# A change to a kernel

A Trainium2 kernel in Tile for eight cores. Each change is traced through the code before it is run; then its result is given, and at the end why.

## The reference

~~~python
import numpy as np
import jax
import jax.numpy as jnp
def _softmax(x, axis=-1):
    return jax.nn.softmax(x, axis=axis)
def _gelu(x):
    return jax.nn.gelu(x, approximate=True)
def _silu(x):
    return jax.nn.silu(x)
def _sigmoid(x):
    return jax.nn.sigmoid(x)
def _layernorm(x, axis=-1, eps=1e-05):
    m = jnp.mean(x, axis=axis, keepdims=True)
    v = jnp.var(x, axis=axis, keepdims=True)
    return (x - m) / jnp.sqrt(v + eps)
def _scatter_add(tgt, idx, src, axis=0):
    return tgt.at[idx].add(src)
def _segment_sum(src, seg, n):
    return jax.ops.segment_sum(src, seg, n)
kernel_name = 'mk_seq_preln_d1_jaxref_r8_8ba3ef'
def setup_float32(seed: int=0):
    np.random.seed(seed)
    _w = jnp.asarray
    def _L0_attn_setup():
        import jax, jax.numpy as jnp
        import numpy as np
        B, S, IN_DIM, D_MODEL, NUM_HEADS = (4, 256, 128, 128, 16)
        HEAD_DIM = D_MODEL // NUM_HEADS
        CAUSAL = True
        NEG = -9000000000000000.0
        def _xavier(key, shape):
            fan_out, fan_in = shape
            limit = (6.0 / (fan_in + fan_out)) ** 0.5
            return jax.random.uniform(key, shape, jnp.float32, -limit, limit)
        key = jax.random.key(0)
        ks = jax.random.split(key, 5)
        x = jax.random.normal(ks[0], (B, S, IN_DIM), jnp.float32)
        Wq = _xavier(ks[1], (D_MODEL, IN_DIM))
        Wk = _xavier(ks[2], (D_MODEL, IN_DIM))
        Wv = _xavier(ks[3], (D_MODEL, IN_DIM))
        Wo = _xavier(ks[4], (D_MODEL, D_MODEL))
        bq = jnp.zeros((D_MODEL,), jnp.float32)
        bk = jnp.zeros((D_MODEL,), jnp.float32)
        bv = jnp.zeros((D_MODEL,), jnp.float32)
        bo = jnp.zeros((D_MODEL,), jnp.float32)
        return {'x': x, 'Wq': Wq, 'bq': bq, 'Wk': Wk, 'bk': bk, 'Wv': Wv, 'bv': bv, 'Wo': Wo, 'bo': bo}
    _L0_attn_in = _L0_attn_setup()
    def _L0_ffn_setup():
        import jax, jax.numpy as jnp
        import numpy as np
        D_MODEL, FF_DIM = (128, 256)
        N_SHARED, N_ROUTED, TOP_K = (1, 8, 2)
        BATCH, SEQ = (2, 256)
        key = jax.random.key(0)
        ks = jax.random.split(key, 8)
        init = lambda k, shape: jax.random.normal(k, shape, jnp.float32) * 0.02
        x = jax.random.normal(ks[0], (BATCH, SEQ, D_MODEL), jnp.float32)
        Wg = init(ks[1], (D_MODEL, N_ROUTED))
        Ws1 = init(ks[2], (D_MODEL, FF_DIM))
        Ws3 = init(ks[3], (D_MODEL, FF_DIM))
        Ws2 = init(ks[4], (FF_DIM, D_MODEL))
        We1 = init(ks[5], (N_ROUTED, D_MODEL, FF_DIM))
        We3 = init(ks[6], (N_ROUTED, D_MODEL, FF_DIM))
        We2 = init(ks[7], (N_ROUTED, FF_DIM, D_MODEL))
        return {'x': x, 'Wg': Wg, 'Ws1': Ws1, 'Ws3': Ws3, 'Ws2': Ws2, 'We1': We1, 'We3': We3, 'We2': We2}
    _L0_ffn_in = _L0_ffn_setup()
    _d = {'L0_attn_x': _L0_attn_in['x'], 'L0_attn_Wq': _L0_attn_in['Wq'], 'L0_attn_bq': _L0_attn_in['bq'], 'L0_attn_Wk': _L0_attn_in['Wk'], 'L0_attn_bk': _L0_attn_in['bk'], 'L0_attn_Wv': _L0_attn_in['Wv'], 'L0_attn_bv': _L0_attn_in['bv'], 'L0_attn_Wo': _L0_attn_in['Wo'], 'L0_attn_bo': _L0_attn_in['bo'], 'L0_ffn_Wg': _L0_ffn_in['Wg'], 'L0_ffn_Ws1': _L0_ffn_in['Ws1'], 'L0_ffn_Ws3': _L0_ffn_in['Ws3'], 'L0_ffn_Ws2': _L0_ffn_in['Ws2'], 'L0_ffn_We1': _L0_ffn_in['We1'], 'L0_ffn_We3': _L0_ffn_in['We3'], 'L0_ffn_We2': _L0_ffn_in['We2']}
    _x0 = _d['L0_attn_x']
    _d['L0_attn_x'] = jax.random.normal(jax.random.fold_in(jax.random.key(0), 1), (4, 1024, 128), dtype=_x0.dtype)
    del _x0
    return _d
def reference_float32(L0_attn_x, L0_attn_Wq, L0_attn_bq, L0_attn_Wk, L0_attn_bk, L0_attn_Wv, L0_attn_bv, L0_attn_Wo, L0_attn_bo, L0_ffn_Wg, L0_ffn_Ws1, L0_ffn_Ws3, L0_ffn_Ws2, L0_ffn_We1, L0_ffn_We3, L0_ffn_We2):
    def _L0_attn_ref(x, Wq, bq, Wk, bk, Wv, bv, Wo, bo):
        import jax, jax.numpy as jnp
        import numpy as np
        B, S, IN_DIM, D_MODEL, NUM_HEADS = (4, 256, 128, 128, 16)
        HEAD_DIM = D_MODEL // NUM_HEADS
        CAUSAL = True
        NEG = -9000000000000000.0
        def _xavier(key, shape):
            fan_out, fan_in = shape
            limit = (6.0 / (fan_in + fan_out)) ** 0.5
            return jax.random.uniform(key, shape, jnp.float32, -limit, limit)
        batch, seq, _ = x.shape
        q = x @ Wq.T + bq
        k = x @ Wk.T + bk
        v = x @ Wv.T + bv
        def split(t):
            return t.reshape(batch, seq, NUM_HEADS, HEAD_DIM).transpose(0, 2, 1, 3)
        q, k, v = (split(q), split(k), split(v))
        scores = jnp.einsum('bhqd,bhkd->bhqk', q, k) / jnp.sqrt(jnp.float32(HEAD_DIM))
        if CAUSAL:
            mask = jnp.tril(jnp.ones((seq, seq), bool))
            scores = jnp.where(mask, scores, jnp.float32(NEG))
        attn = jax.nn.softmax(scores, axis=-1)
        out = jnp.einsum('bhqk,bhkd->bhqd', attn, v)
        out = out.transpose(0, 2, 1, 3).reshape(batch, seq, D_MODEL)
        return out @ Wo.T + bo
    def _L0_ffn_ref(x, Wg, Ws1, Ws3, Ws2, We1, We3, We2):
        import jax, jax.numpy as jnp
        import numpy as np
        D_MODEL, FF_DIM = (128, 256)
        N_SHARED, N_ROUTED, TOP_K = (1, 8, 2)
        BATCH, SEQ = (2, 256)
        B, S, d = x.shape
        E = Wg.shape[1]
        xf = x.reshape(-1, d)
        T = xf.shape[0]
        gates = jax.nn.sigmoid(xf @ Wg)
        vals, idx = jax.lax.top_k(gates, TOP_K)
        vals = vals / vals.sum(axis=-1, keepdims=True)
        w = jnp.zeros((T, E), x.dtype).at[jnp.arange(T)[:, None], idx].add(vals)
        shared = jax.nn.silu(xf @ Ws1) * (xf @ Ws3) @ Ws2
        h = jax.nn.silu(jnp.einsum('td,edf->tef', xf, We1)) * jnp.einsum('td,edf->tef', xf, We3)
        routed = jnp.einsum('tef,efd,te->td', h, We2, w)
        out = (shared + routed) / (N_SHARED + TOP_K)
        return out.reshape(B, S, d)
    x = L0_attn_x
    x = x + _L0_attn_ref(_layernorm(x, axis=-1), L0_attn_Wq, L0_attn_bq, L0_attn_Wk, L0_attn_bk, L0_attn_Wv, L0_attn_bv, L0_attn_Wo, L0_attn_bo)
    x = x + _L0_ffn_ref(_layernorm(x, axis=-1), L0_ffn_Wg, L0_ffn_Ws1, L0_ffn_Ws3, L0_ffn_Ws2, L0_ffn_We1, L0_ffn_We3, L0_ffn_We2)
    return x
_drawn_inputs = setup_float32
def setup_float32(seed=0):
    import zlib
    import numpy as np
    out = dict(_drawn_inputs(seed))
    spreads = {'L0_attn_bq': (0.0, 0.664),
     'L0_attn_bk': (0.0, 0.8),
     'L0_attn_bv': (0.0, 0.1),
     'L0_attn_bo': (0.0, 0.1)}
    factors = {'L0_ffn_Wg': 8.0,
     'L0_ffn_Ws1': 8.0,
     'L0_ffn_Ws3': 8.0,
     'L0_ffn_Ws2': 8.0,
     'L0_ffn_We1': 8.0,
     'L0_ffn_We3': 8.0,
     'L0_ffn_We2': 8.0}
    for name, (base, spread) in spreads.items():
        noise = np.random.default_rng([zlib.crc32(name.encode()), seed]).standard_normal(out[name].shape)
        drawn = base * np.exp(spread * noise) if base else spread * noise
        out[name] = jnp.asarray(drawn.astype(out[name].dtype))
    for name, factor in factors.items():
        out[name] = (out[name] * factor).astype(out[name].dtype)
    return out
def setup_inputs():
    return {k: jnp.asarray(v).astype(jnp.bfloat16) for k, v in setup_float32(0).items()}
def reference(**inputs):
    out = reference_float32(**{k: v.astype(jnp.float32) for k, v in inputs.items()})
    return jax.tree.map(lambda v: v.astype(jnp.bfloat16), out)
~~~

## The kernel

This version passes the check below.

~~~python
from contextlib import ExitStack
import ml_dtypes
import numpy as np
from concourse import bass, mybir
BF = mybir.dt.bfloat16
FH = mybir.dt.float16
F32 = mybir.dt.float32
ACT = mybir.ActivationFunctionType
ALU = mybir.AluOpType
ENG = mybir.EngineType
EPS = 1e-5
H, NS = 16, 4
MASKED = -60000.0
SCALE = 1.0 / float(np.sqrt(8.0))
def input_shard_spec():
    return {"L0_attn_x": (("core_a", "core_b"), None, None)}
def kernel(tc, ins, outs):
    nc = tc.nc
    out = outs[0]
    x = ins["L0_attn_x"]
    par = nc.gpsimd.partition_id() & 1
    par_pe = {}
    k = np.arange(128)[:, None]
    i = np.arange(64)[None, :]
    masks = np.stack([np.where(k <= 2 * i + p, 0.0, MASKED) for p in range(2)], 0).astype(np.float16)
    mask_d = nc.inline_tensor(masks, name="causal_masks")
    hm = np.zeros((128, H, 128), np.float16)
    for h in range(H):
        hm[8 * h : 8 * h + 8, h, :] = 1.0
    hm_d = nc.inline_tensor(hm, name="head_masks")
    eyes = np.stack([np.eye(128, dtype=ml_dtypes.bfloat16).view(np.float16), np.eye(128, dtype=np.float16)], 1)
    id_d = nc.inline_tensor(eyes, name="idents_bf_fh")
    sel = np.zeros((8, 8, 128), np.float16)
    for e in range(8):
        sel[e, e, :] = 1.0
    sel_d = nc.inline_tensor(sel, name="expert_sel")
    with ExitStack() as st:
        cp = st.enter_context(tc.sbuf_pool(name="const", bufs=1))
        wk = st.enter_context(tc.sbuf_pool(name="work", bufs=2))
        pp = st.enter_context(tc.sbuf_pool(name="probs", bufs=8))
        sm = st.enter_context(tc.sbuf_pool(name="small", bufs=4))
        psS = st.enter_context(tc.psum_pool(name="psS", bufs=2))
        psA = st.enter_context(tc.psum_pool(name="psA", bufs=1))
        tl = st.enter_context(tc.sbuf_pool(name="tail", bufs=8))
        x4 = st.enter_context(tc.sbuf_pool(name="x2", bufs=NS))
        psH = st.enter_context(tc.psum_pool(name="psH", bufs=2))
        x_sb = cp.tile([128, 8, 128], BF, name="x_sb")
        xv = x[0].rearrange("(s p) d -> p s d", p=128)
        idents = cp.tile([128, 2, 128], FH, name="idents")
        ident, idh = idents[:, 0, :].bitcast(BF), idents[:, 1, :]
        wraw = cp.tile([128, 4, 128], BF, name="wraw")
        bqk = cp.tile([128, 2], BF, name="bqk")
        hmask = cp.tile([128, H, 128], FH, name="hmask")
        bvo = cp.tile([128, 2, 128], BF, name="bvo")
        cmask = cp.tile([128, 64], FH, name="cmask")
        xq = cp.tile([128, NS, 128], BF, name="xq")
        wg = cp.tile([128, 8], BF, name="wg")
        esel = cp.tile([8, 8, 128], FH, name="esel")
        w1 = cp.tile([128, 9, 256], BF, name="w1")
        w3 = cp.tile([128, 9, 256], BF, name="w3")
        w2 = cp.tile([128, 9, 2, 128], BF, name="w2")
        def attn_in(nm):
            return ins["L0_attn_" + nm]
        def ffn_in(nm):
            return ins["L0_ffn_" + nm]
        nc.sync.dma_start(out=x_sb[:, 0:2, :], in_=xv[:, 0:2, :])
        nc.scalar.dma_start(out=idents[:], in_=id_d[:, :, :])
        nc.sync.dma_start(out=wraw[:, 0, :], in_=attn_in("Wq")[:, :])
        nc.scalar.dma_start(out=wraw[:, 1, :], in_=attn_in("Wk")[:, :])
        nc.sync.dma_start(out=hmask[:, 0:8, :], in_=hm_d[:, 0:8, :])
        nc.sync.dma_start(out=bqk[:, 0:1], in_=attn_in("bq")[:, None])
        nc.sync.dma_start(out=bqk[:, 1:2], in_=attn_in("bk")[:, None])
        nc.gpsimd.dma_start(out=cmask[:], in_=mask_d[bass.ds(par, 1), :, :].rearrange("o k i -> (o k) i"))
        nc.sync.dma_start(out=x_sb[:, 2:4, :], in_=xv[:, 2:4, :])
        nc.sync.dma_start(out=wraw[:, 2, :], in_=attn_in("Wv")[:, :])
        nc.sync.dma_start(out=bvo[:, 0, :], in_=attn_in("bv")[None, :].to_broadcast([128, 128]))
        nc.sync.dma_start(out=hmask[:, 8:16, :], in_=hm_d[:, 8:16, :])
        nc.sync.dma_start(out=x_sb[:, 4:8, :], in_=xv[:, 4:8, :])
        nc.sync.dma_start(out=wraw[:, 3, :], in_=attn_in("Wo")[:, :])
        nc.sync.dma_start(out=bvo[:, 1, :], in_=attn_in("bo")[None, :].to_broadcast([128, 128]))
        nc.gpsimd.dma_start(
            out=xq[:], in_=x[0].rearrange("(j p t) d -> p j t d", p=128, t=2)[:, :, bass.ds(par, 1), :].rearrange("p j t d -> p j (t d)")
        )
        nc.sync.dma_start(out=wg[:], in_=ffn_in("Wg")[:, :])
        nc.sync.dma_start(out=esel[:], in_=sel_d[:, :, :])
        nc.sync.dma_start(out=w1[:, 8, :], in_=ffn_in("Ws1")[:, :])
        nc.sync.dma_start(out=w3[:, 8, :], in_=ffn_in("Ws3")[:, :])
        nc.sync.dma_start(out=w2[:, 8], in_=ffn_in("Ws2").rearrange("(c f) d -> f c d", f=128))
        nc.sync.dma_start(out=w1[:, 0:8, :], in_=ffn_in("We1").rearrange("e d f -> d e f"))
        nc.sync.dma_start(out=w3[:, 0:8, :], in_=ffn_in("We3").rearrange("e d f -> d e f"))
        for c in range(2):
            nc.sync.dma_start(out=w2[:, 0:8, c, :], in_=ffn_in("We2").rearrange("e (c f) d -> c f e d", f=128)[c])
        nhalf = cp.tile([128, 8], F32, name="nhalf")
        vaug = cp.tile([128, 8, H, 9], BF, name="vaug")
        bqkf = cp.tile([128, 2], F32, name="bqkf")
        idf = cp.tile([128, 128], F32, name="idf")
        wT = cp.tile([128, 3, 128], BF, name="wT")
        woT = cp.tile([128, 128], F32, name="woT")
        epst = cp.tile([128, 1], F32, name="epst")
        xn = cp.tile([128, 8, 128], FH, name="xn")
        xT = cp.tile([128, 8, 128], FH, name="xT")
        kT = cp.tile([128, 8, 128], FH, name="kT")
        qm = [cp.tile([128, H, 128], FH, name=f"qm{j}") for j in range(NS)]
        mv = cp.tile([128, 8, 2], F32, name="mv")
        rstd = cp.tile([128, 8], F32, name="rstd")
        xb = cp.tile([128, NS, 128], F32, name="xb")
        osb = [cp.tile([128, 128], BF, name=f"osb{j}") for j in range(NS)]
        every = [cp.tile([128, 8, 128], BF, name=f"every{j}") for j in range(NS)]
        xTq = xT[:].rearrange("p s t -> p (s t)").rearrange("p (j i t) -> p j i t", j=NS, t=2)
        sched = tc.manual_schedule(engines={ENG.PE, ENG.Activation, ENG.DVE, ENG.Pool})
        st.enter_context(sched)
        qs = {}
        def bn(src, mvt):
            stt = sm.tile([128, 6], F32, name="bnst")
            nc.vector.bn_stats(stt[:], src)
            nc.vector.bn_aggr(mvt, stt[:])
        def p_stats(j):
            stt = sm.tile([128, 2, 6], F32, name="bnst2")
            for n in range(2):
                nc.vector.bn_stats(stt[:, n, :], x_sb[:, 2 * j + n, :])
            for n in range(2):
                nc.vector.bn_aggr(mv[:, 2 * j + n, :], stt[:, n, :])
        def p_rstd_pool(j):
            sl = slice(2 * j, 2 * j + 2)
            ve = sm.tile([128, 2], F32, name="ve")
            nc.vector.tensor_scalar_add(ve[:], mv[:, sl, 1], EPS)
            nc.gpsimd.tensor_tensor(rstd[:, sl], ve[:], nhalf[:, 0:2], ALU.pow)
        def p_xn(j, eng):
            for s in (2 * j, 2 * j + 1):
                eng.tensor_scalar(xn[:, s, :], x_sb[:, s, :], mv[:, s, 0:1], rstd[:, s : s + 1], ALU.subtract, ALU.mult)
        def p_xT_mm(j):
            pt = psH.tile([128, 2, 128], FH, tag="hg", name="pt")
            for s in (2 * j, 2 * j + 1):
                nc.tensor.transpose(pt[:, s - 2 * j, :], xn[:, s, :], idh)
            return pt
        def p_xT_cp(j, pt):
            nc.vector.tensor_copy(xT[:, 2 * j : 2 * j + 2, :], pt[:])
        def p_qk_mm(j):
            pk = psH.tile([128, 512], F32, tag="hg", name="pk")
            nc.tensor.matmul(pk[:, 0:128], wT[:, 0, :], xTq[:, j, :, bass.ds(par_pe[0], 1)], start=True, stop=True)
            nc.tensor.matmul(pk[:, 256:512], wT[:, 1, :], xT[:, 2 * j : 2 * j + 2, :], start=True, stop=True)
            return pk
        def p_qk_cp(j, pk):
            q = wk.tile([128, 128], FH, name="q")
            qs[j] = q
            nc.vector.tensor_scalar_add(q[:], pk[:, 0:128], bqkf[:, 0:1])
            kp = pk[:, 256:512].rearrange("p (s t) -> p s t", s=2)
            kt = kT[:, 2 * j : 2 * j + 2, :]
            if j < 2:
                nc.scalar.activation(kt, kp, ACT.Identity, bias=bqkf[:, 1:2])
            else:
                nc.vector.tensor_scalar_add(kt, kp, bqkf[:, 1:2])
        def p_qm(j, eng, h0, n):
            eng.tensor_tensor(qm[j][:, h0 : h0 + n, :], qs[j][:].unsqueeze(1).to_broadcast([128, n, 128]), hmask[:, h0 : h0 + n, :], ALU.mult)
        def p_v_mm(j):
            pv_ = psH.tile([128, 2, 128], F32, tag="hg", name="pvp")
            for s in (2 * j, 2 * j + 1):
                nc.tensor.matmul(pv_[:, s - 2 * j, :], xT[:, s, :], wT[:, 2, :], start=True, stop=True)
            return pv_
        def p_v_cp(j, pv_):
            for s in (2 * j, 2 * j + 1):
                nc.vector.tensor_tensor(
                    vaug[:, s, :, 0:8],
                    pv_[:, s - 2 * j, :].rearrange("p (h d) -> p h d", h=H),
                    bvo[:, 0, :].rearrange("p (h d) -> p h d", h=H),
                    ALU.add,
                )
        def p_wT_mm(n):
            pw = psH.tile([128, 128], BF, tag="hg", name="pw")
            nc.tensor.transpose(pw[:], wraw[:, n, :], ident)
            return pw
        def p_wT_cp(n, pw):
            nc.vector.tensor_copy(woT[:] if n == 3 else wT[:, n, :], pw[:])
        units = []
        for j in range(NS):
            order = [2 * j, 2 * j + 1] + list(range(2 * j))
            for kb in order:
                if kb == 2 * j + 1:
                    units.append((j, kb, list(range(16)), 64))
                else:
                    units.append((j, kb, list(range(8)), 0))
                    units.append((j, kb, list(range(8, 16)), 0))
        n_u = len(units)
        s_tiles, p_tiles, pv_t = {}, {}, {}
        last_of = {j: max(u for u in range(n_u) if units[u][0] == j) for j in range(NS)}
        pv_left = {j: sum(len(un[2]) for un in units if un[0] == j) for j in range(NS)}
        pv_first = {j: True for j in range(NS)}
        def e_qk(u):
            j, kb, heads, c0 = units[u]
            n = len(heads)
            s = psS.tile([128, 1024], F32, tag="S", name="S")
            s_tiles[u] = s
            for g in range(2):
                hs = heads[g * n // 2 : (g + 1) * n // 2]
                m = kb >= 2 * j
                nc.tensor.matmul(
                    s[:, 512 * g : 512 * (g + 1)], kT[:, kb, :], qm[j][:, hs[0] : hs[-1] + 1, c0:128], start=True, stop=not m
                )
                if m:
                    sv = s[:, 512 * g : 512 * (g + 1)].rearrange("p (h q) -> p h q", h=n // 2)[:, :, 0:64]
                    nc.tensor.matmul(sv, idh, cmask[:].unsqueeze(1).to_broadcast([128, n // 2, 64]), start=False, stop=True)
        def e_exp(u):
            j, kb, heads, c0 = units[u]
            n, w = len(heads), 128 - c0
            p = pp.tile([128, n, w], BF, tag="P", name="P")
            p_tiles[u] = p
            nc.scalar.activation(p[:], s_tiles.pop(u)[:].rearrange("p (h q) -> p h q", h=n), ACT.Exp, scale=SCALE)
        def e_pv(u):
            j, kb, heads, c0 = units[u]
            if j not in pv_t:
                pv_t[j] = psA.tile([128, H, 9], F32, tag="pv", name="pv")
            p = p_tiles.pop(u)
            for a, h in enumerate(heads):
                pv_left[j] -= 1
                nc.tensor.matmul(
                    pv_t[j][c0:128, h, :], p[:, a, :], vaug[:, kb, h, :], start=pv_first[j], stop=pv_left[j] == 0, skip_group_check=True
                )
                pv_first[j] = False
        x1s, x2Ts, ys = {}, {}, {}
        def misc(shape, dt, name):
            return psA.tile(shape, dt, tag="misc", name=name)
        attn = {}
        def normalise(j):
            pv = pv_t[j]
            rl = sm.tile([128, H], F32, name="rl")
            a = wk.tile([128, H, 8], F32, name="a")
            attn[j] = a
            return [
                lambda: nc.vector.reciprocal(rl[:], pv[:, :, 8]),
                lambda: nc.vector.tensor_tensor(a[:], pv[:, :, 0:8], rl[:].unsqueeze(2).to_broadcast([128, H, 8]), ALU.mult),
            ]
        def g_post(j):
            a = attn[j]
            yield []
            pt = misc([128, 128], F32, "pat")
            nc.tensor.transpose(pt[:], a[:].rearrange("p h d -> p (h d)"), idf[:])
            yield None
            aT = wk.tile([128, 128], F32, name="aT")
            yield [lambda: nc.vector.tensor_copy(aT[:], pt[:])]
            po = misc([128, 128], F32, "po")
            nc.tensor.matmul(po[:], aT[:], woT[:], start=True, stop=True)
            yield None
            x1 = tl.tile([128, 128], F32, tag="x1", name="x1")
            x1s[j] = x1
            mv2 = sm.tile([128, 2], F32, name="mv2")
            stt = sm.tile([128, 6], F32, name="bnst")
            ve = sm.tile([128, 1], F32, name="ve2")
            yield [
                lambda: nc.vector.tensor_tensor(x1[:], po[:], xb[:, j, :], ALU.add),
                lambda: nc.vector.bn_stats(stt[:], x1[:]),
                lambda: nc.vector.bn_aggr(mv2[:], stt[:]),
                lambda: nc.vector.tensor_scalar_add(ve[:], mv2[:, 1:2], EPS),
            ]
            r2 = sm.tile([128, 1], F32, name="r2")
            nc.gpsimd.tensor_tensor(r2[:], ve[:], nhalf[:, 0:1], ALU.pow)
            yield None
            xn2 = wk.tile([128, 128], FH, name="xn2")
            x2T = x4.tile([128, 9, 128], FH, tag="x2T", name="x2T")
            x2Ts[j] = x2T
            yield [lambda: nc.vector.tensor_scalar(xn2[:], x1[:], mv2[:, 0:1], r2[:], ALU.subtract, ALU.mult)]
            pt2 = misc([128, 128], FH, "pt2")
            nc.tensor.transpose(pt2[:], xn2[:], idh)
            yield None
            yield [lambda: nc.vector.tensor_copy(x2T[:, 8, :], pt2[:])]
            pg = misc([128, 8], F32, "pg")
            pgs[j] = pg
            nc.tensor.matmul(pg[:], x2T[:, 8, :], wg[:], start=True, stop=True)
            yield None
        pgs, ths = {}, {}
        def e_gate(j):
            ths[j] = sm.tile([128, 8], F32, name="th")
            nc.scalar.activation(ths[j][:], pgs.pop(j)[:], ACT.Tanh, scale=0.5)
        def topk(th, dt):
            g = sm.tile([128, 8], F32, name="g")
            m8 = sm.tile([128, 8], F32, name="m8")
            den = sm.tile([128, 1], F32, name="den")
            rest = sm.tile([128, 8], F32, name="rest")
            rden = sm.tile([128, 1], F32, name="rden")
            seln = sm.tile([128, 8], F32, name="seln")
            wgt = sm.tile([128, 8], dt, name="wgt")
            return wgt, [
                lambda: nc.vector.tensor_scalar(g[:], th[:], 0.5, 0.5, ALU.mult, ALU.add),
                lambda: nc.vector.max(m8[:], g[:]),
                lambda: nc.vector.memset(m8[:, 2:8], -1.0),
                lambda: nc.vector.tensor_tensor(den[:], m8[:, 0:1], m8[:, 1:2], ALU.add),
                lambda: nc.vector.match_replace(rest[:], m8[:], g[:], 0.0),
                lambda: nc.vector.reciprocal(rden[:], den[:]),
                lambda: nc.vector.tensor_tensor(seln[:], g[:], rest[:], ALU.subtract),
                lambda: nc.vector.tensor_scalar(wgt[:], seln[:], rden[:], None, ALU.mult),
            ]
        def g_route(j):
            yield []
            yield None
            wgt, ops = topk(ths[j], FH)
            yield ops[:4]
            yield None
            yield ops[4:]
            pwt = misc([8, 128], FH, "pwt")
            nc.tensor.transpose(pwt[:], wgt[:], idh)
            yield None
            wgT = sm.tile([8, 128], FH, name="wgT")
            yield [lambda: nc.vector.tensor_copy(wgT[:], pwt[:])]
            x2T = x2Ts[j]
            for c in range(2):
                pb = misc([128, 4, 128], F32, "pb")
                for e in range(4):
                    nc.tensor.matmul(pb[:, e, :], esel[:, 4 * c + e, :], wgT[:], start=True, stop=True)
                yield None
                yield [
                    lambda pb=pb, c=c: nc.vector.tensor_tensor(
                        x2T[:, 4 * c : 4 * c + 4, :], pb[:], x2T[:, 8, :].unsqueeze(1).to_broadcast([128, 4, 128]), ALU.mult
                    )
                ]
            yield None
        def mm_h(o, j, e):
            for f in range(2):
                nc.tensor.matmul(o[:, f, :], w1[:, e, 128 * f : 128 * f + 128], x2Ts[j][:, 8, :], start=True, stop=True)
        def mm_g(o, j, e):
            for f in range(2):
                nc.tensor.matmul(o[:, f, :], w3[:, e, 128 * f : 128 * f + 128], x2Ts[j][:, e, :], start=True, stop=True)
        def mm_y(j, b, e, first, last):
            for f in range(2):
                nc.tensor.matmul(ys[j][:], b[:, f, :], w2[:, e, f, :], start=first and f == 0, stop=last and f == 1)
        prods = {}
        def wide_h(s, j, es):
            for n, e in enumerate(es):
                mm_h(s[:, n], j, e)
        def wide_g(s, j, es):
            for n, e in enumerate(es):
                mm_g(s[:, n], j, e)
        def wide_silu(h, es):
            a = tl.tile([128, len(es), 2, 128], BF, tag="tsilu", name="tsilu")
            nc.scalar.activation(a[:], h[:, 0 : len(es)], ACT.Silu)
            return a
        def wide_prod(a, g, j, es, k):
            b = tl.tile([128, len(es), 2, 128], BF, tag="tprod", name="tprod")
            nc.vector.scalar_tensor_tensor(b[:], a[:], k, g[:, 0 : len(es)], ALU.mult, ALU.mult)
            for n, e in enumerate(es):
                prods[j, e] = b[:, n]
        JOBS = ((8,), (0, 1), (2, 3), (4, 5), (6, 7))
        def phase2():
            jobs = [(j, es) for j in range(NS) for es in JOBS]
            posts.append(g_slot_post(NS - 1))
            def e_y(j, es):
                if es == JOBS[0]:
                    ys[j] = psA.tile([128, 128], F32, tag="pv", name="y")
                for e in es:
                    mm_y(j, prods[j, e], e, e == 8, e == 7)
                if es == JOBS[-1]:
                    nc.vector.scalar_tensor_tensor(osb[j][:], ys[j][:], 1.0 / 3.0, x1s[j][:], ALU.mult, ALU.add)
                    send(j)
            for op in normalise(NS - 1):
                op()
            prev = None
            for n, (j, es) in enumerate(jobs):
                if n % 3 < 2:
                    s = psS.tile([128, 2, 2, 2, 128], F32, tag="S", name="hgw")
                    h, g = s[:, 0], s[:, 1]
                else:
                    h, g = [psH.tile([128, 2, 2, 128], F32, tag="hg", name="hgw2")[:] for _ in range(2)]
                if state["posts"] == "pe" and posts:
                    resume(posts)
                    state["posts"] = "dve"
                for i in list(pgs):
                    e_gate(i)
                wide_h(h, j, es)
                wide_g(g, j, es)
                a = wide_silu(h, es)
                if n >= 2:
                    e_y(*jobs[n - 2])
                if posts:
                    for op in resume(posts) or ():
                        op()
                    state["posts"] = "pe"
                if prev:
                    wide_prod(*prev)
                prev = (a, g, j, es, 1.0)
            assert not posts
            wide_prod(*prev)
            for n in (2, 1):
                e_y(*jobs[-n])
        ov = out.rearrange("b (j p t) d -> j p b t d", j=NS, t=2)
        def send(j):
            inc = cc.remote_dma_broadcast_einops(every[j][:], osb[j][:], remote_sem=cc.sems[j], repeat="R p f -> S p R f")
            cc.wait_inc(cc.sems[j], inc, acquire=[every[j][:]])
            nc.sync.dma_start(out=ov[j], in_=every[j][:].rearrange("p (b t) d -> p b t d", t=2))
        cc = st.enter_context(tc.collective(replica_groups=[list(range(8))], shared_outs=[e[:] for e in every], sems=NS))
        warm = cp.tile([128, 512], FH, name="warm")
        nc.vector.memset(warm[:], 0.0)
        nc.vector.memset(epst[:], EPS)
        nc.gpsimd.memset(nhalf[:], -0.5)
        nc.gpsimd.memset(vaug[:, :, :, 8:9], 1.0)
        nc.gpsimd.tensor_copy(idf[:], ident)
        wps = psA.tile([128, 512], F32, tag="misc", name="wps")
        def warm_up(n, w=512):
            for _ in range(n):
                nc.tensor.matmul(wps[:, 0:w], warm[:, 0:128], warm[:, 0:w], start=True, stop=True)
        warm_up(4)
        par_pe[0] = nc.tensor.partition_id() & 1
        warm_up(1)
        p_stats(0)
        sd = sm.tile([128, 2], F32, name="sd")
        nc.scalar.activation(sd[:], mv[:, 0:2, 1], ACT.Sqrt, bias=epst[:])
        nc.vector.reciprocal(rstd[:, 0:2], sd[:])
        pw = psH.tile([128, 2, 128], BF, tag="hg", name="pwqk")
        for n in range(2):
            nc.tensor.transpose(pw[:, n, :], wraw[:, n, :], ident)
            warm_up(3, 128)
        nc.scalar.copy(wT[:, 0:2, :], pw[:])
        nc.scalar.preload_act_table(ACT.Exp)
        p_xn(0, nc.vector)
        pt = p_xT_mm(0)
        warm_up(4, 128)
        p_xT_cp(0, pt)
        p_stats(1)
        p_rstd_pool(1)
        nc.vector.tensor_copy(bqkf[:], bqk[:])
        pk = p_qk_mm(0)
        warm_up(4)
        p_qk_cp(0, pk)
        p_qm(0, nc.vector, 0, 4)
        p_qm(0, nc.vector, 4, 4)
        e_qk(0)
        p_xn(1, nc.vector)
        pt = p_xT_mm(1)
        p_qm(0, nc.vector, 8, 8)
        e_qk(1)
        p_xT_cp(1, pt)
        pk = p_qk_mm(1)
        e_exp(0)
        e_exp(1)
        p_qk_cp(1, pk)
        e_qk(2)
        pw = p_wT_mm(2)
        p_qm(1, nc.vector, 0, 4)
        p_qm(1, nc.vector, 4, 4)
        p_wT_cp(2, pw)
        pvp = p_v_mm(0)
        p_qm(1, nc.vector, 8, 8)
        p_stats(2)
        p_rstd_pool(2)
        p_v_cp(0, pvp)
        p_xn(2, nc.vector)
        def g_prologue():
            yield []
            pt2 = p_xT_mm(2)
            pw = p_wT_mm(3)
            yield None
            nc.gpsimd.tensor_tensor(xb[:], xq[:], bvo[:, 1, :].unsqueeze(1).to_broadcast([128, NS, 128]), ALU.add)
            yield [lambda: p_xT_cp(2, pt2), lambda: p_wT_cp(3, pw)]
            pk2 = p_qk_mm(2)
            pvp1 = p_v_mm(1)
            yield None
            yield [lambda: p_qk_cp(2, pk2), lambda: p_v_cp(1, pvp1)]
            p_qm(2, nc.gpsimd, 0, 4)
            p_qm(2, nc.gpsimd, 4, 4)
            pvp2 = p_v_mm(2)
            yield None
            yield [lambda: p_v_cp(2, pvp2), lambda: p_stats(3)]
            p_qm(2, nc.gpsimd, 8, 4)
            p_qm(2, nc.gpsimd, 12, 4)
            p_rstd_pool(3)
            yield None
            yield [lambda: p_xn(3, nc.vector)]
            pt3 = p_xT_mm(3)
            yield None
            yield [lambda: p_xT_cp(3, pt3)]
            pk3 = p_qk_mm(3)
            yield None
            yield [lambda: p_qk_cp(3, pk3)]
            p_qm(3, nc.gpsimd, 0, 4)
            pvp3 = p_v_mm(3)
            yield None
            yield [lambda: p_v_cp(3, pvp3)]
            for g in range(4, H, 4):
                p_qm(3, nc.gpsimd, g, 4)
                yield None
                yield []
            yield None
        def g_slot_post(j):
            yield from g_post(j)
            yield from g_route(j)
        def resume(queue):
            while queue:
                r = next(queue[0], "end")
                if r != "end":
                    return r
                queue.pop(0)
            return None
        def weave(streams):
            streams = [list(x) for x in streams if x]
            while streams:
                for x in streams:
                    x.pop(0)()
                streams = [x for x in streams if x]
        pros, posts = [g_prologue()], []
        pend_pv, fin = [], []
        state = {"pros": "dve", "posts": "dve"}
        def pe_phase(name, queue):
            if state[name] == "pe" and queue:
                resume(queue)
                state[name] = "dve"
                return []
            if queue:
                r = resume(queue)
                if queue:
                    state[name] = "pe"
                return r or []
            return []
        for u in range(n_u):
            for j in list(pgs):
                e_gate(j)
            if u > 1:
                e_exp(u)
            if 3 <= u + 1 < n_u:
                e_qk(u + 1)
            streams = [normalise(j) for j in fin]
            posts.extend(g_slot_post(j) for j in fin)
            fin = []
            post_ops = pe_phase("posts", posts)
            if state["posts"] == "dve" and posts:
                post_ops = pe_phase("posts", posts)
            weave([pe_phase("pros", pros)])
            weave([[f for x in streams for f in x]])
            weave([post_ops])
            fresh = any(w >= 0 and units[w][0] != units[u][0] for w in (u - 1, u - 2))
            pend_pv.append((u + (3 if fresh else 2 if u < 8 else 1), u))
            for dl, v in sorted(pend_pv):
                if dl <= u:
                    e_pv(v)
                    pend_pv.remove((dl, v))
                    if pv_left[units[v][0]] == 0 and units[v][0] < NS - 1:
                        fin.append(units[v][0])
        nc.scalar.preload_act_table_set("silu_and_others")
        for dl, v in sorted(pend_pv):
            e_pv(v)
        phase2()
~~~

## The check

Each version is built for the chip and then run in the instruction-level simulator with its race detector on. The run must end, and the outputs must be finite and agree with the reference within bounds. A version can fail by a data race, a semaphore race, a deadlock, NaN or inf, wrong values, a read of memory that it has not written, or a refusal by the build. The simulator fills memory that was never written with NaN and refuses most reads of bytes that still belong to an earlier tile. Tile gives a tile its slot at its first write; tiles of one tag take their slots in the order in which the code first writes them, while other ready work may be reordered; a deadlock over slots is found when the kernel is built. The race detector takes semaphore waits and drains, with what follows from them, as order. Queue order serves between TensorE's matmuls and transposes, except in the row-tile case below; on another engine it does not order a compute instruction's write after an earlier compute instruction's read, whatever the distance. It also counts as data races, when nothing orders them, two engines on one PSUM bank and 32-partition quadrant, reads included; two matmuls from different row tiles of one tiling mode into one bank and quadrant; and two Pool instructions in which different Q7 cores both read or both write the same 16 partitions, the cores being counted from each operand's start partition. A wait on an engine's compute instruction covers its earlier compute instructions. Most reads of SBUF or PSUM bytes last written under another tensor's name are refused, padding included.

## Change 1, to the kernel above

~~~diff
--- before.py
+++ after.py
@@ -39,11 +39,10 @@
         wk = st.enter_context(tc.sbuf_pool(name="work", bufs=2))
         pp = st.enter_context(tc.sbuf_pool(name="probs", bufs=8))
         sm = st.enter_context(tc.sbuf_pool(name="small", bufs=4))
-        psS = st.enter_context(tc.psum_pool(name="psS", bufs=2))
+        psS = st.enter_context(tc.psum_pool(name="psS", bufs=3))
         psA = st.enter_context(tc.psum_pool(name="psA", bufs=1))
         tl = st.enter_context(tc.sbuf_pool(name="tail", bufs=8))
         x4 = st.enter_context(tc.sbuf_pool(name="x2", bufs=NS))
-        psH = st.enter_context(tc.psum_pool(name="psH", bufs=2))
         x_sb = cp.tile([128, 8, 128], BF, name="x_sb")
         xv = x[0].rearrange("(s p) d -> p s d", p=128)
         idents = cp.tile([128, 2, 128], FH, name="idents")
@@ -55,7 +54,8 @@
         cmask = cp.tile([128, 64], FH, name="cmask")
         xq = cp.tile([128, NS, 128], BF, name="xq")
         wg = cp.tile([128, 8], BF, name="wg")
-        esel = cp.tile([8, 8, 128], FH, name="esel")
+        esel = cp.tile([128, 8, 128], FH, name="esel")
+        wgtw = [cp.tile([128, 128], FH, name=f"wgtw{j}") for j in range(NS)]
         w1 = cp.tile([128, 9, 256], BF, name="w1")
         w3 = cp.tile([128, 9, 256], BF, name="w3")
         w2 = cp.tile([128, 9, 2, 128], BF, name="w2")
@@ -82,7 +82,7 @@
             out=xq[:], in_=x[0].rearrange("(j p t) d -> p j t d", p=128, t=2)[:, :, bass.ds(par, 1), :].rearrange("p j t d -> p j (t d)")
         )
         nc.sync.dma_start(out=wg[:], in_=ffn_in("Wg")[:, :])
-        nc.sync.dma_start(out=esel[:], in_=sel_d[:, :, :])
+        nc.sync.dma_start(out=esel[0:8], in_=sel_d[:, :, :])
         nc.sync.dma_start(out=w1[:, 8, :], in_=ffn_in("Ws1")[:, :])
         nc.sync.dma_start(out=w3[:, 8, :], in_=ffn_in("Ws3")[:, :])
         nc.sync.dma_start(out=w2[:, 8], in_=ffn_in("Ws2").rearrange("(c f) d -> f c d", f=128))
@@ -129,14 +129,14 @@
             for s in (2 * j, 2 * j + 1):
                 eng.tensor_scalar(xn[:, s, :], x_sb[:, s, :], mv[:, s, 0:1], rstd[:, s : s + 1], ALU.subtract, ALU.mult)
         def p_xT_mm(j):
-            pt = psH.tile([128, 2, 128], FH, tag="hg", name="pt")
+            pt = psS.tile([128, 2, 128], FH, tag="S", name="pt")
             for s in (2 * j, 2 * j + 1):
                 nc.tensor.transpose(pt[:, s - 2 * j, :], xn[:, s, :], idh)
             return pt
         def p_xT_cp(j, pt):
             nc.vector.tensor_copy(xT[:, 2 * j : 2 * j + 2, :], pt[:])
         def p_qk_mm(j):
-            pk = psH.tile([128, 512], F32, tag="hg", name="pk")
+            pk = psS.tile([128, 512], F32, tag="S", name="pk")
             nc.tensor.matmul(pk[:, 0:128], wT[:, 0, :], xTq[:, j, :, bass.ds(par_pe[0], 1)], start=True, stop=True)
             nc.tensor.matmul(pk[:, 256:512], wT[:, 1, :], xT[:, 2 * j : 2 * j + 2, :], start=True, stop=True)
             return pk
@@ -153,7 +153,7 @@
         def p_qm(j, eng, h0, n):
             eng.tensor_tensor(qm[j][:, h0 : h0 + n, :], qs[j][:].unsqueeze(1).to_broadcast([128, n, 128]), hmask[:, h0 : h0 + n, :], ALU.mult)
         def p_v_mm(j):
-            pv_ = psH.tile([128, 2, 128], F32, tag="hg", name="pvp")
+            pv_ = psS.tile([128, 2, 128], F32, tag="S", name="pvp")
             for s in (2 * j, 2 * j + 1):
                 nc.tensor.matmul(pv_[:, s - 2 * j, :], xT[:, s, :], wT[:, 2, :], start=True, stop=True)
             return pv_
@@ -166,7 +166,7 @@
                     ALU.add,
                 )
         def p_wT_mm(n):
-            pw = psH.tile([128, 128], BF, tag="hg", name="pw")
+            pw = psS.tile([128, 128], BF, tag="S", name="pw")
             nc.tensor.transpose(pw[:], wraw[:, n, :], ident)
             return pw
         def p_wT_cp(n, pw):
@@ -270,14 +270,14 @@
         def e_gate(j):
             ths[j] = sm.tile([128, 8], F32, name="th")
             nc.scalar.activation(ths[j][:], pgs.pop(j)[:], ACT.Tanh, scale=0.5)
-        def topk(th, dt):
+        def topk(th, j):
             g = sm.tile([128, 8], F32, name="g")
             m8 = sm.tile([128, 8], F32, name="m8")
             den = sm.tile([128, 1], F32, name="den")
             rest = sm.tile([128, 8], F32, name="rest")
             rden = sm.tile([128, 1], F32, name="rden")
             seln = sm.tile([128, 8], F32, name="seln")
-            wgt = sm.tile([128, 8], dt, name="wgt")
+            wgt = wgtw[j][:, 0:8]
             return wgt, [
                 lambda: nc.vector.tensor_scalar(g[:], th[:], 0.5, 0.5, ALU.mult, ALU.add),
                 lambda: nc.vector.max(m8[:], g[:]),
@@ -286,19 +286,19 @@
                 lambda: nc.vector.match_replace(rest[:], m8[:], g[:], 0.0),
                 lambda: nc.vector.reciprocal(rden[:], den[:]),
                 lambda: nc.vector.tensor_tensor(seln[:], g[:], rest[:], ALU.subtract),
-                lambda: nc.vector.tensor_scalar(wgt[:], seln[:], rden[:], None, ALU.mult),
+                lambda: nc.vector.tensor_scalar(wgt, seln[:], rden[:], None, ALU.mult),
             ]
         def g_route(j):
             yield []
             yield None
-            wgt, ops = topk(ths[j], FH)
+            wgt, ops = topk(ths[j], j)
             yield ops[:4]
             yield None
             yield ops[4:]
-            pwt = misc([8, 128], FH, "pwt")
-            nc.tensor.transpose(pwt[:], wgt[:], idh)
-            yield None
-            wgT = sm.tile([8, 128], FH, name="wgT")
+            pwt = misc([128, 128], FH, "pwt")
+            nc.tensor.transpose(pwt[:], wgtw[j][:], idh)
+            yield None
+            wgT = sm.tile([128, 128], FH, name="wgT")
             yield [lambda: nc.vector.tensor_copy(wgT[:], pwt[:])]
             x2T = x2Ts[j]
             for c in range(2):
@@ -353,11 +353,8 @@
                 op()
             prev = None
             for n, (j, es) in enumerate(jobs):
-                if n % 3 < 2:
-                    s = psS.tile([128, 2, 2, 2, 128], F32, tag="S", name="hgw")
-                    h, g = s[:, 0], s[:, 1]
-                else:
-                    h, g = [psH.tile([128, 2, 2, 128], F32, tag="hg", name="hgw2")[:] for _ in range(2)]
+                s = psS.tile([128, 2, 2, 2, 128], F32, tag="S", name="hgw")
+                h, g = s[:, 0], s[:, 1]
                 if state["posts"] == "pe" and posts:
                     resume(posts)
                     state["posts"] = "dve"
@@ -391,6 +388,9 @@
         nc.gpsimd.memset(nhalf[:], -0.5)
         nc.gpsimd.memset(vaug[:, :, :, 8:9], 1.0)
         nc.gpsimd.tensor_copy(idf[:], ident)
+        nc.gpsimd.memset(esel[:], 0.0)
+        for j in range(NS):
+            nc.gpsimd.memset(wgtw[j][:], 0.0)
         wps = psA.tile([128, 512], F32, tag="misc", name="wps")
         def warm_up(n, w=512):
             for _ in range(n):
@@ -402,7 +402,7 @@
         sd = sm.tile([128, 2], F32, name="sd")
         nc.scalar.activation(sd[:], mv[:, 0:2, 1], ACT.Sqrt, bias=epst[:])
         nc.vector.reciprocal(rstd[:, 0:2], sd[:])
-        pw = psH.tile([128, 2, 128], BF, tag="hg", name="pwqk")
+        pw = psS.tile([128, 2, 128], BF, tag="S", name="pwqk")
         for n in range(2):
             nc.tensor.transpose(pw[:, n, :], wraw[:, n, :], ident)
             warm_up(3, 128)
@@ -454,11 +454,11 @@
             yield [lambda: p_qk_cp(2, pk2), lambda: p_v_cp(1, pvp1)]
             p_qm(2, nc.gpsimd, 0, 4)
             p_qm(2, nc.gpsimd, 4, 4)
-            pvp2 = p_v_mm(2)
-            yield None
-            yield [lambda: p_v_cp(2, pvp2), lambda: p_stats(3)]
             p_qm(2, nc.gpsimd, 8, 4)
             p_qm(2, nc.gpsimd, 12, 4)
+            pvp2 = p_v_mm(2)
+            yield None
+            yield [lambda: p_v_cp(2, pvp2), lambda: p_stats(3)]
             p_rstd_pool(3)
             yield None
             yield [lambda: p_xn(3, nc.vector)]
@@ -512,8 +512,8 @@
                 e_gate(j)
             if u > 1:
                 e_exp(u)
-            if 3 <= u + 1 < n_u:
-                e_qk(u + 1)
+            if 3 <= u + 2 < n_u:
+                e_qk(u + 2)
             streams = [normalise(j) for j in fin]
             posts.extend(g_slot_post(j) for j in fin)
             fin = []
~~~

### Trace

1. The diff, in order.
 - Pools: `psS` goes from 2 to 3 bufs, and `psH` is removed.
 - `esel` grows from [8,8,128] to [128,8,128]. Four `wgtw{j}` tiles [128,128] FH are added.
 - The DMA of `sel_d` now targets `esel[0:8]`.
 - `pt`, `pk`, `pvp`, `pw` and `pwqk` move to tag `S` of `psS`.
 - `topk` writes `wgtw[j][:, 0:8]`. `pwt` and `wgT` become [128,128].
 - `phase2` takes every h/g pair from one `S` tile.
 - Pool memsets of `esel[:]` and of each `wgtw[j]` are added after `idf`.
 - In `g_prologue`, `p_qm(2, .., 8/12)` moves ahead of `p_v_mm(2)`.
 - `e_qk(u + 1)` becomes `e_qk(u + 2)`.

2. PSUM space. An `S` tile is [128,1024] F32, 4 KiB or 2 banks. Three slots take 6 banks, and `misc` and `pv` take one each. The sum is 8, which is all that the Trainium skill's PSUM page gives a partition. It fits exactly. SBUF growth per partition is small: `wgtw` adds 4 × 256 B, and `esel` already reserved 2 KiB on every partition.

3. Can the pre-loop code run out of `S` slots? First writes come as pwqk, pt0, pk0, S0, pt1, S1, pk1, S2, pw2, pvp0. S0, pt1 and S1 are live together. pk1 then waits for `p_xT_cp(1, pt)`, whose DVE predecessors need only pk0's result and earlier inputs. S2 waits for `e_exp(0)`, which needs only S0. pw2 and pvp0 wait for `e_exp(1)` and for pk1's two copies, none of which needs a later PE instruction. No cycle here.

4. Loop, first trips. The guard `3 <= u + 2` emits nothing at u=0, `e_qk(3)` at u=1 and `e_qk(4)` at u=2. Units 0, 1 and 2 were emitted before the loop, so none is skipped or repeated. At u=1 the prologue also writes pt2 and pw3 while S2 and S3 are unread. That makes four tiles for three slots. Is that a deadlock? pw3 can take S2's slot after `e_exp(2)`, the next Activation step, which depends on the finished `e_qk(2)`. `e_qk(4)` then waits for pt2's or pw3's copy on DVE, or for `e_exp(3)`, and no such copy waits for `e_qk(4)`. The same pattern at u=3 (S4, S5, pk2, pvp1) resolves through `e_exp(4)` or pk2's copies.

5. A middle trip. Could `e_gate` ahead of `e_exp(u+1)` depend on a PE instruction behind the blocked one? `post_ops = pe_phase("posts", posts)` runs before `weave([pe_phase("pros", pros)])`, so the pg matmul precedes that trip's prologue matmuls on PE. Prologue copies also precede `normalise` on DVE, so they do not sit behind a reciprocal that needs a later `e_pv`. P tiles have eight slots, and pending PVs lag at most three trips. This closes.

6. Does the deeper `e_qk` outrun its operands? Units 0-2 belong to j=0, 3-9 to j=1, 10-20 to j=2 and 21-35 to j=3.
 - `e_qk(10)` is emitted at u=8. `p_qk_cp(2)` is at u=4 and all of qm[2] now at u=5.
 - `e_qk(21)` at u=19 needs qm[3] heads 0-7, written at u=13 and u=15.
 - `e_qk(22)` at u=20 needs heads 8-15, written at u=17 and u=19.
 - kT blocks 6 and 7 are written at u=12.
 - The last is `e_qk(35)` at u=33.
 Every read follows its write in program order.

7. `phase2`. Trip n reuses a slot from trip n-3. Its silu ran at n-3 and its `wide_prod` at n-2, both earlier. Half `s[:, 0]` is 2·2·128·4 = 2048 B, one bank, and `s[:, 1]` is the next, so silu on h and PE writes to g use different banks. At n=0 the slots come from units 33-35, whose exps are already emitted. No conflict found.

8. Router transpose. `wgtw[j]` is zeroed by Pool, then DVE writes columns 0-7. The full [128,128] transpose therefore reads only written bytes, and rows 8-127 of `wgT` are 0. FH in, FH out and FH identity match. `misc` holds 256 B per partition. `wgT` is fully written by its copy before the K=128 matmul. Legal and initialised.

9. Now `esel`. The matmul `esel[:, 4 * c + e, :]` with `wgT[:]` contracts over 128 partitions, so rows 8-127 must be finite. `nc.gpsimd.memset(esel[:], 0.0)` writes them. Who writes rows 0-7 last? `nc.sync.dma_start(out=esel[0:8], in_=sel_d[:, :, :])` stands in the DMA block near the top. The memset stands much later, after `nc.gpsimd.tensor_copy(idf[:], ident)`, and covers `esel[:]`, rows 0-7 included. Both write one tile, so the overlap is a write-after-write dependency taken in traced order: the memset waits for the DMA. No race, then, but the one-hot rows are replaced by zeros. No later line writes `esel`.

10. Follow it for j=0. `pb[:, e, :]` = zeros.T @ `wgT` = 0 for e = 0..7. `x2T[:, 0:8, :]` = 0 · x2T[:, 8, :] = 0. `mm_g` for each routed e gives g = 0, so `wide_prod` yields silu(h)·0 = 0 and `mm_y` adds nothing. Only e=8, which reads `x2T[:, 8, :]`, contributes. The middle tiles and j=3 behave the same.

11. Is the loss large enough to see? Expert weights have spread 0.02·8 = 0.16, so h and g are near 0.16·√128 ≈ 1.8. A routed expert's y is then several units. With two normalised gates and the 1/3, the missing term is near 1 per element, beside an x of unit spread. All values stay finite, because zero times finite is zero.

12. Weighing. The slot order under three shared `S` buffers was the riskiest for a build-time deadlock, and steps 3 to 5 give a free path for each wait. The memset over `esel` is certain on every schedule and removes the routed experts from every token. The forecast is a run that ends with finite but wrong outputs.

Verdict before the run: it gives wrong values (chance of passing: 3 in 100).

### Result

The version gave wrong values.

~~~text
AssertionError: relative error 5.272375e-01 > 2e-2
assert 0.527237548344726 < 0.02
~~~

## Trying a fix

Step 9 found this fault. The relative error of 5.272375e-01, against the bound 2e-2, fits a lost routed term: `nc.gpsimd.memset(esel[:], 0.0)` lands after the load from `sel_d`. This repair zeroes first and loads `esel[0:8]` afterwards, keeping rows 8-127 at zero.

~~~diff
--- before.py
+++ after.py
@@ -83,5 +83,4 @@
         )
         nc.sync.dma_start(out=wg[:], in_=ffn_in("Wg")[:, :])
-        nc.sync.dma_start(out=esel[0:8], in_=sel_d[:, :, :])
         nc.sync.dma_start(out=w1[:, 8, :], in_=ffn_in("Ws1")[:, :])
         nc.sync.dma_start(out=w3[:, 8, :], in_=ffn_in("Ws3")[:, :])
@@ -390,4 +389,5 @@
         nc.gpsimd.tensor_copy(idf[:], ident)
         nc.gpsimd.memset(esel[:], 0.0)
+        nc.sync.dma_start(out=esel[0:8], in_=sel_d[:, :, :])
         for j in range(NS):
             nc.gpsimd.memset(wgtw[j][:], 0.0)
~~~

The load is now traced after the memset, so it waits for the zeros and leaves the one-hot rows in place; the `pb` matmuls come later and wait for the load. No tile or space total changes. `send` already issues a sync DMA under the manual schedule, so the new place should build. The remaining risk is a second value fault, hidden by the lost term, and the transposed weights and slot order show none. Chance of passing: 92 in 100.

The patched version passed the check.

The run confirms the cure: the patched version passed, though it was not run on a chip. Tracing the load of `esel[0:8]` after the memset keeps rows 8-127 at zero and the one-hot rows intact. The added order is one wait of the load for the memset, which writing both to rows 0-7 requires. It gives up only the load's early place on the sync queue; all of the change stays.

## Why change 1 failed

The deciding rule is Tile's tracking of write-after-write dependencies, applied to the order of the lines: the last ordered write to the rows wins. In the original kernel `esel` had 8 partitions and no memset, so its load was the only write.

A chip would compute the same wrong output, since the memset waits for the load there too; not run.

The trace in hindsight. The forecast was right, and by the real cause. Step 9 decided it by asking who writes rows 0-7 last; steps 10 and 11 hold too. The counts that bear on the other doubts hold when recounted: PSUM 3 × 2 + 1 + 1 = 8 banks; units 0-2, 3-9, 10-20 and 21-35; `e_qk(21)` at u=19 after writes at u=13 and u=15. The first result settles the slot doubts of steps 3 to 5: the build found no deadlock and the run reached the comparison. No race or unwritten read was reported either, in line with steps 6 to 8. The patched version passed with the slots and the deeper `e_qk` unchanged, so no second value fault was hidden behind the first.

To carry over. When a tile is widened and a memset is added to zero its new rows, find the write that fills the old rows and check which of the two overlapping writes is traced last. Tile's ordering prevents a race but keeps whatever the later write leaves.
